# A change to a kernel

A Trainium2 kernel in Tile for eight cores. Each change is traced through the code before it is run; then its result is given, and at the end why.

## The inputs

From the reference program:

~~~python
kernel_name = 'mk_xattn_ffn_d1_seqx_r8_fcc498'
~~~

The reference program's inputs, by name, type and shape, before any split over the cores:

~~~text
x: bfloat16 [16, 128, 256]
ctx_512: bfloat16 [16, 128, 64]
L0_ffn_wg_router: bfloat16 [32, 256]
L0_ffn_w_gate: bfloat16 [32, 256, 176]
L0_ffn_w_up: bfloat16 [32, 256, 176]
L0_ffn_w_down: bfloat16 [32, 176, 256]
L0_ffn_ws_gate: bfloat16 [256, 352]
L0_ffn_ws_up: bfloat16 [256, 352]
L0_ffn_ws_down: bfloat16 [352, 256]
~~~

## The kernel

This version passes the check below.

~~~python
import numpy as np
import ml_dtypes
import concourse.bass as bass
import concourse.tile as tile
from concourse import mybir
from concourse.libnrt import get_dma_mask_from_physical, logical_to_physical_core_id, PhysicalAddress
_N_CORES = 8
BF = mybir.dt.bfloat16
F32 = mybir.dt.float32
ALU = mybir.AluOpType
ACTF = mybir.ActivationFunctionType
AX = mybir.AxisListType
NE = 32
CAP = 768.0
N_WARM = 18
IF_ENG = [mybir.EngineType.PE, mybir.EngineType.DVE, mybir.EngineType.Activation]
def input_shard_spec() -> dict[str, tuple]:
    return {
        "x": (("core_a", "core_b", "hbm"), None, None),
        "ctx_512": (("core_a", "core_b", "hbm"), None, None),
    }
def _const_table():
    p = np.arange(128)
    ident = np.eye(128)
    tri = (p[:, None] < p[None, :]).astype(np.float64)
    sel = np.zeros((128, 4, 128))
    for r in range(4):
        for q in range(128):
            sel[8 * r + q // 16, r, q] = 1.0
    cols = [ident, tri, sel.reshape(128, 512)]
    return np.concatenate(cols, axis=1).astype(ml_dtypes.bfloat16)
def _lt_table():
    t = np.zeros((8, 8, 128))
    for pid in range(8):
        t[pid, :pid, :] = 1.0
    return t.reshape(8, 1024).astype(ml_dtypes.bfloat16)
def kernel(tc: tile.TileContext, ins: dict, outs: list) -> None:
    nc = tc.nc
    out = outs[0]
    x, ctx = ins["x"], ins["ctx_512"]
    wr = ins["L0_ffn_wg_router"]
    wg, wu, wd = ins["L0_ffn_w_gate"], ins["L0_ffn_w_up"], ins["L0_ffn_w_down"]
    sg, su, sd = ins["L0_ffn_ws_gate"], ins["L0_ffn_ws_up"], ins["L0_ffn_ws_down"]
    ctab = nc.inline_tensor(_const_table(), name="ctab")
    ltab = nc.inline_tensor(_lt_table(), name="ltab")
    wt_dram = [nc.dram_tensor(f"wt_dram{b}", [NE, 128], BF) for b in range(2)]
    with (
        tc.sbuf_pool(name="const", bufs=1) as cp,
        tc.sbuf_pool(name="wts", bufs=1) as wp,
        tc.sbuf_pool(name="act", bufs=1) as ap,
        tc.sbuf_pool(name="rot", bufs=4) as rp,
        tc.psum_pool(name="ps", bufs=1) as pp,
    ):
        def order(insts):
            for prev, nxt in zip(insts, insts[1:]):
                tc.add_manual_dep(nxt.ins, prev.ins.name, mybir.DependencyInfo(
                    mybir.DependencyClass.NoSync, mybir.DependencyReason.DATA))
        def pa(shape, dt=F32):
            return pp.tile(shape, dt, tag="a", bufs=3, name="psa")
        def pm(shape, dt=F32):
            return pp.tile(shape, dt, tag="m", bufs=2, name="psm")
        qp = [ap.tile([128, 2, 4, 4, 32], BF, name=f"qp{b}") for b in range(2)]
        kp = ap.tile([128, 4, 4, 32], BF, name="kp")
        ones = cp.tile([128, 128], BF, name="ones")
        recv = [ap.tile([128, 7, 256], BF, name=f"recv{b}") for b in range(2)]
        vaug = ap.tile([128, 2, 8, 9], BF, name="vaug")
        warm = cp.tile([1, 1], F32, name="warm")
        mhalf = cp.tile([128, 1], F32, name="mhalf")
        nc.gpsimd.memset(mhalf[:], -0.5)
        nc.gpsimd.memset(kp[:], 0.0)
        nc.gpsimd.memset(vaug[:, :, :, 8:9], 1.0)
        nc.gpsimd.memset(kp[:, :, :, 8:9], 1.0)
        nc.vector.memset(warm[:], 0.0)
        nc.vector.memset(ones[:], 1.0)
        nc.vector.memset(qp[0][:], 0.0)
        nc.vector.memset(qp[1][:], 0.0)
        xs = ap.tile([128, 2, 256], BF, name="xs")
        nc.sync.dma_start(out=xs[:], in_=x[:, :, :].rearrange("b s e -> s b e"))
        cs = ap.tile([128, 2, 64], BF, name="cs")
        nc.scalar.dma_start(out=cs[:], in_=ctx[:, :, :].rearrange("b s e -> s b e"))
        ca = cp.tile([128, 128], BF, name="ca")
        nc.sync.dma_start(out=ca[:], in_=ctab[:, 0:128])
        nc.scalar.activation(warm[:], warm[:], ACTF.Exp)
        cb = cp.tile([128, 640], BF, name="cb")
        ident = ca[:, 0:128]
        tri = cb[:, 0:128]
        sel = cb[:, 128:640]
        wrs = cp.tile([NE, 256], BF, name="wrs")
        lt = cp.tile([1, 8, 128], BF, name="lt")
        pid = nc.sync.partition_id()
        wgt, wut = [], []
        for c in range(4):
            g_t = wp.tile([128, 8, 2, 176], BF, name=f"wg{c}")
            u_t = wp.tile([128, 8, 2, 176], BF, name=f"wu{c}")
            for h in range(2):
                lo = 8 * c + 4 * h
                for t_, w_ in ((g_t, wg), (u_t, wu)):
                    nc.sync.dma_start(
                        out=t_[:, 4 * h:4 * h + 4, :, :],
                        in_=w_[lo:lo + 4, :, :].rearrange("e (p k) f -> p e k f", k=2),
                    )
            wgt.append(g_t)
            wut.append(u_t)
            if c == 0:
                nc.sync.dma_start(out=cb[:], in_=ctab[:, 128:768])
                nc.sync.dma_start(out=wrs[:], in_=wr[:, :])
                nc.sync.dma_start(out=lt[:], in_=ltab[bass.ds(pid, 1), :].rearrange("o (r t) -> o r t", r=8))
        rgt = [wp.tile([128, 2, 3, 8, 16], BF, name=f"rg{c}") for c in range(4)]
        rut = [wp.tile([128, 2, 3, 8, 16], BF, name=f"ru{c}") for c in range(4)]
        sgt = wp.tile([128, 2, 384], BF, name="sgt")
        sut = wp.tile([128, 2, 384], BF, name="sut")
        sdt = wp.tile([128, 3, 256], BF, name="sdt")
        nc.sync.dma_start(out=sgt[:, :, 0:352], in_=sg[:, :].rearrange("(p k) f -> p k f", k=2))
        nc.sync.dma_start(out=sut[:, :, 0:352], in_=su[:, :].rearrange("(p k) f -> p k f", k=2))
        nc.sync.dma_start(out=sdt[:, 0:2, :], in_=sd[0:256, :].rearrange("(k p) d -> p k d", p=128))
        nc.sync.dma_start(out=sdt[0:96, 2, :], in_=sd[256:352, :])
        wdf = wp.tile([128, NE, 256], BF, name="wdf")
        wdr = wp.tile([128, 12, 256], BF, name="wdr")
        for c in range(4):
            nc.sync.dma_start(
                out=wdf[:, 8 * c:8 * c + 8, :],
                in_=wd[8 * c:8 * c + 8, 0:128, :].rearrange("e p d -> p e d"),
            )
        for e in range(NE):
            r, pc = divmod(e, 8)
            nc.sync.dma_start(
                out=wdr[16 * pc:16 * pc + 16, 3 * r:3 * r + 3, :],
                in_=wd[e, 128:176, :].rearrange("(j q) d -> q j d", j=3),
            )
        def bn(st, i, src):
            i_ = nc.vector.bn_stats(st[:, i, :], src)
            return i_
        def layernorm_stats(st, tag):
            mv = rp.tile([128, 2], F32, name="mv", tag=f"mv{tag}", bufs=2)
            ag0 = nc.vector.bn_aggr(mv[:], st[:])
            rs = rp.tile([128, 1], F32, name="rs", tag=f"rs{tag}", bufs=2)
            ve = rp.tile([128, 1], F32, name="ve", tag=f"ve{tag}", bufs=2)
            ag = nc.vector.tensor_scalar(ve[:], mv[:, 1:2], 1e-5, None, op0=ALU.add)
            pw = nc.gpsimd.tensor_tensor(rs[:], ve[:], mhalf[:], ALU.pow)
            return mv, rs, pw, ag
        ln1, bns = [], []
        for b in range(2):
            st = rp.tile([128, 1, 6], F32, name="st", tag="stq", bufs=2)
            bns.append(bn(st, 0, xs[:, b, :]))
            ln1.append(layernorm_stats(st, "q"))
        pool_seq = [ln1[0][2], ln1[1][2]]
        nc.scalar.copy(kp[:, :, :, 0:8], cs[:].rearrange("p b (j k d) -> p (b j) k d", j=2, k=4))
        nc.scalar.copy(vaug[:, :, :, 0:8], cs[:].rearrange("p b (k d) -> p b k d", k=8))
        sq = rp.tile([128, 16, 8], F32, name="sq", bufs=1)
        cv = cs[:].rearrange("p b (k d) -> p (b k) d", d=8)
        sq_i = nc.vector.tensor_tensor(sq[:], cv, cv, ALU.mult)
        kn = rp.tile([128, 16], F32, name="kn", bufs=1)
        kn_i = nc.vector.reduce_sum(kn[:], sq[:], axis=AX.X)
        kb = rp.tile([128, 16], BF, name="kb", bufs=1)
        kb_i = nc.vector.tensor_scalar(kb[:], kn[:], 110.0, None, op0=ALU.is_gt)
        kps = pm([128, 4, 128], BF)
        for i in range(4):
            nc.tensor.transpose(kps[:, i, :], kp[:, i].rearrange("p k d -> p (k d)"), ident)
        kT = ap.tile([128, 4, 128], BF, name="kT")
        nc.scalar.copy(kT[:], kps[:])
        fps = pm([1, 16])
        nc.tensor.matmul(fps[:], lhsT=ones[:, 0:1], rhs=kb[:], start=True, stop=True)
        flag = ap.tile([1, 1], mybir.dt.int32, name="flag")
        fl_i = nc.vector.tensor_reduce(flag[:], fps[:], axis=AX.X, op=ALU.max)
        qT = [[ap.tile([128, 4, 128], BF, name=f"qT{b}{j}") for j in range(2)] for b in range(2)]
        def q_transposes(b, ps):
            r_ = []
            for j in range(2):
                qps = ps([128, 4, 128], BF)
                for g in range(4):
                    nc.tensor.transpose(qps[:, g, :], qp[b][:, j, g].rearrange("p k d -> p (k d)"), ident)
                if j == 1 and b == 0:
                    nc.scalar.copy(qT[b][j][:], qps[:])
                else:
                    r_.append(nc.vector.tensor_copy(qT[b][j][:], qps[:]))
            return r_
        def subtract_max(b):
            for j in range(2):
                mxs = rp.tile([128, 4, 4], F32, name="mxs", bufs=2)
                for h in range(2):
                    S = pa([128, 2, 4, 128])
                    for k2 in range(2):
                        k = 2 * h + k2
                        for g in range(4):
                            nc.tensor.matmul(
                                S[:, k2, g, :], lhsT=qT[b][j][32 * k:32 * k + 8, g, :],
                                rhs=kT[32 * k:32 * k + 8, 2 * b + j, :], start=True, stop=True)
                    nc.vector.tensor_reduce(mxs[:, 2 * h:2 * h + 2, :], S[:], axis=AX.X, op=ALU.max)
                nc.vector.tensor_scalar(
                    qp[b][:, j, :, :, 8], mxs[:].rearrange("p k g -> p g k"), -1.0, None, op0=ALU.mult)
            q_transposes(b, pm)
        dve = [[], []]
        for b in range(2):
            for j in range(2):
                dve[b].append(nc.vector.tensor_scalar(
                    qp[b][:, j, :, :, 0:8],
                    xs[:, b, 128 * j:128 * j + 128].rearrange("p (k g d) -> p g k d", k=4, g=4),
                    ln1[b][0][:, 0:1], ln1[b][1][:], op0=ALU.subtract, op1=ALU.mult))
            if b == 0:
                dve[b] += q_transposes(b, pa)
                unsafe = nc.values_load(flag[0:1, 0:1], engines=IF_ENG, min_val=0, max_val=1)
            else:
                dve[b] += q_transposes(b, pm)
            with tc.If(unsafe > 0):
                subtract_max(b)
        order([bns[0], ln1[0][3], sq_i, bns[1], ln1[1][3]] + dve[0][0:2] + [kn_i, kb_i, dve[0][2], fl_i]
              + dve[1] + [nc.vector.memset(recv[b][:], 0.0) for b in range(2)])
        x1, xnT, los, ln2, dvs, t_is, av_is, warms = [], [], [], [], [], [], [], []
        for b in range(2):
            x1_ = ap.tile([128, 256], F32, name=f"x1_{b}")
            st = rp.tile([128, 2, 6], F32, name="st", tag="sth", bufs=2)
            dv = []
            for j in range(2):
                o = pm([128, 16, 9])
                for h in range(2):
                    t_ = pa([128, 2, 512])
                    for k2 in range(2):
                        k = 2 * h + k2
                        t_i = nc.tensor.matmul(
                            t_[:, k2, :], lhsT=kT[32 * k:32 * k + 9, 2 * b + j, :],
                            rhs=qT[b][j][32 * k:32 * k + 9].rearrange("p g s -> p (g s)"), start=True, stop=True)
                    t_is.append(t_i)
                    p_ = rp.tile([128, 8, 128], BF, name="p", tag="P", bufs=4)
                    last_exp = nc.scalar.activation(
                        p_[:].rearrange("p g s -> p (g s)"), t_[:].rearrange("p k s -> p (k s)"), ACTF.Exp,
                        scale=float(1.0 / np.sqrt(8.0)))
                    for i in range(8):
                        kk = 4 * j + 2 * h + i // 4
                        av_i = nc.tensor.matmul(o[:, 8 * h + i, :], lhsT=p_[:, i, :], rhs=vaug[:, b, kk, :], start=True, stop=True)
                    av_is.append(av_i)
                rc = rp.tile([128, 16, 1], F32, name="rc", bufs=2)
                cols = slice(128 * j, 128 * j + 128)
                dv.append(nc.vector.reciprocal(rc[:], o[:, :, 8:9]))
                at = rp.tile([128, 16, 8], F32, name="at", bufs=2)
                dv.append(nc.vector.tensor_tensor(at[:], o[:, :, 0:8], rc[:].to_broadcast([128, 16, 8]), ALU.mult))
                dv.append(nc.vector.tensor_tensor(
                    x1_[:, cols], at[:].rearrange("p h d -> p (h d)"), xs[:, b, cols], ALU.add))
                dv.append(bn(st, j, x1_[:, cols]))
            mv2, rs2, pw2, ag = layernorm_stats(st, "h")
            dv.append(ag)
            h_ = ap.tile([128, 256], BF, name=f"hi{b}")
            hi_i = nc.vector.tensor_scalar(h_[:], x1_[:], mv2[:, 0:1], rs2[:], op0=ALU.subtract, op1=ALU.mult)
            hps = pm([128, 8, 128], BF)
            for i in range(N_WARM if b == 0 else 0):
                warms.append(nc.tensor.transpose(hps[:, 2 + i % 6, :], ident, ident))
            for k in range(2):
                nc.tensor.transpose(hps[:, k, :], h_[:, k::2], ident)
            hT = ap.tile([128, 2, 128], BF, name=f"hT{b}")
            ht_i = nc.vector.tensor_copy(hT[:], hps[:, 0:2, :])
            xf = rp.tile([128, 256], F32, name="xf", bufs=2)
            xi = nc.gpsimd.tensor_scalar(xf[:], x1_[:], mv2[:, 0:1], rs2[:], op0=ALU.subtract, op1=ALU.mult)
            lo_ = rp.tile([128, 256], BF, name="lo", bufs=2)
            li = nc.gpsimd.tensor_tensor(lo_[:], xf[:], h_[:], ALU.subtract)
            x1.append(x1_)
            xnT.append(hT)
            los.append(lo_)
            ln2.append([pw2, xi, li])
            dvs.append((dv, hi_i, ht_i))
        order([av_is[3], warms[0]])
        order([t_is[5], warms[1]])
        order([warms[5], t_is[6], av_is[4], warms[6]])
        order([warms[11], t_is[7], av_is[5], warms[12]])
        def pack(c):
            for k in range(2):
                for d_, w_ in ((rgt[c], wgt[c]), (rut[c], wut[c])):
                    packs[c].append(nc.gpsimd.tensor_copy(d_[:, k], w_[:, :, k, 128:176].rearrange("p e (j q) -> p j e q", j=3)))
        packs = [[], [], [], []]
        for c in range(4):
            pack(c)
        order(pool_seq + packs[0] + ln2[0] + packs[1] + ln2[1] + packs[2] + packs[3])
        for t_ in (sgt, sut):
            nc.gpsimd.memset(t_[:, :, 352:384], 0.0)
        nc.gpsimd.memset(sdt[96:128, 2, :], 0.0)
        wrT = cp.tile([128, 2, NE], BF, name="wrT")
        wps = pm([128, 2, NE], BF)
        for k in range(2):
            nc.tensor.transpose(wps[:, k, :], wrs[:, k::2], ident[0:NE, 0:NE])
        wrt_i = nc.vector.tensor_copy(wrT[:], wps[:])
        masks, wgts = [], []
        NEG = -3.0e38
        def route(b):
            seq = []
            lps = pm([128, 2, 128], BF)
            for k in range(2):
                nc.tensor.transpose(lps[:, k, :], los[b][:, k::2], ident)
            loT = rp.tile([128, 2, 128], BF, name="loT", bufs=2)
            seq.append(nc.vector.tensor_copy(loT[:], lps[:]))
            lg = pm([128, NE])
            for i, src in enumerate((xnT[b], loT)):
                for k in range(2):
                    nc.tensor.matmul(lg[:], lhsT=src[:, k, :], rhs=wrT[:, k, :], start=(i + k == 0), stop=(i + k == 2))
            lc = rp.tile([128, NE + 2], F32, name="lc", bufs=2)
            nc.vector.memset(lc[:, NE:NE + 2], NEG)
            seq.append(nc.vector.tensor_copy(lc[:, 0:NE], lg[:]))
            m8 = rp.tile([128, 8], F32, name="m8", bufs=2)
            seq.append(nc.vector.max(m8[:], lc[:, 0:NE]))
            seq.append(nc.vector.memset(m8[:, 6:8], NEG))
            er = rp.tile([128, NE + 2], F32, name="er", bufs=2)
            seq.append(nc.vector.match_replace(er[:], m8[:], lc[:], -3.3e38))
            mk = ap.tile([128, NE], BF, name=f"mk{b}")
            seq.append(nc.vector.tensor_scalar(mk[:], er[:, 0:NE], -3.2e38, None, op0=ALU.is_lt))
            masks.append(mk)
            z = rp.tile([128, NE], F32, name="z", bufs=2)
            seq.append(nc.vector.tensor_scalar(z[:], lc[:, 0:NE], m8[:, 0:1], -1.0, op0=ALU.subtract, op1=ALU.add))
            sz = rp.tile([128, NE], F32, name="sz", bufs=2)
            si = nc.scalar.activation(sz[:], z[:], ACTF.Silu)
            order([last_exp, si])
            dz = rp.tile([128, NE], F32, name="dz", bufs=2)
            seq.append(nc.vector.tensor_tensor(dz[:], z[:], sz[:], ALU.subtract))
            seq.append(nc.vector.reciprocal(dz[:], dz[:]))
            ee = rp.tile([128, NE], F32, name="ee", bufs=2)
            seq.append(nc.vector.tensor_tensor(ee[:], sz[:], dz[:], ALU.mult))
            es = rp.tile([128, NE], F32, name="es", bufs=2)
            seq.append(nc.vector.tensor_tensor(es[:], ee[:], mk[:], ALU.mult))
            zz = rp.tile([128, 2], F32, name="zz", bufs=2)
            seq.append(nc.vector.reduce_sum(zz[:, 0:1], ee[:], axis=AX.X))
            seq.append(nc.vector.reduce_sum(zz[:, 1:2], es[:], axis=AX.X))
            den = rp.tile([128, 1], F32, name="den", bufs=2)
            seq.append(nc.vector.scalar_tensor_tensor(den[:], zz[:, 0:1], 1e-20, zz[:, 1:2], op0=ALU.mult, op1=ALU.add))
            rd = rp.tile([128, 1], F32, name="rd", bufs=2)
            seq.append(nc.vector.reciprocal(rd[:], den[:]))
            wt = ap.tile([128, NE], F32, name=f"wt{b}")
            seq.append(nc.vector.tensor_scalar(wt[:], es[:], rd[:], None, op0=ALU.mult))
            wgts.append(wt)
            return seq
        routes = [route(b) for b in range(2)]
        cps = pm([2, NE])
        for b in range(2):
            nc.tensor.matmul(cps[:], lhsT=ones[:, 0:2], rhs=masks[b][:], start=(b == 0), stop=(b == 1))
        cnt = ap.tile([2, NE], BF, name="cnt")
        cnt_i = nc.vector.tensor_copy(cnt[:], cps[:])
        allc = ap.tile([2, 8, NE], BF, name="allc")
        with tc.collective(replica_groups=[list(range(8))], shared_outs=[allc[:]], sems=1) as cc:
            inc = cc.remote_dma_broadcast_einops(allc[:], cnt[:], remote_sem=cc.sems[0], repeat="R p f -> S p R f")
            cc.wait_inc(cc.sems[0], inc, acquire=[allc[:]])
        tall = [ap.tile([128, 44, 128], BF, name=f"tall{b}") for b in range(2)]
        shh = [ap.tile([128, 3, 128], BF, name=f"shh{b}") for b in range(2)]
        def glu(b, n, gw, uw, dst):
            gu = pa([128, 2, 4, 128])
            g_, u_ = gu[:, 0], gu[:, 1]
            for i in range(n):
                for k in range(2):
                    nc.tensor.matmul(g_[:, i, :], lhsT=gw(i, k), rhs=xnT[b][:, k, :], start=(k == 0), stop=(k == 1))
            for i in range(n):
                for k in range(2):
                    nc.tensor.matmul(u_[:, i, :], lhsT=uw(i, k), rhs=xnT[b][:, k, :], start=(k == 0), stop=(k == 1))
            s_ = rp.tile([128, 4, 128], BF, name="s", tag="silu", bufs=4)
            si = nc.scalar.activation(s_[:, 0:n, :], g_[:, 0:n, :], ACTF.Silu)
            order([last_exp, si])
            return nc.vector.tensor_tensor(dst, s_[:, 0:n, :], u_[:, 0:n, :], ALU.mult)
        def gate_up(b):
            tm = []
            for c in range(4):
                for h in range(2):
                    tm.append(glu(b, 4,
                        lambda i, k: wgt[c][:, 4 * h + i, k, 0:128],
                        lambda i, k: wut[c][:, 4 * h + i, k, 0:128],
                        tall[b][:, 11 * c + 4 * h:11 * c + 4 * h + 4, :]))
                tm.append(glu(b, 3,
                    lambda i, k: rgt[c][:, k, i].rearrange("p e q -> p (e q)"),
                    lambda i, k: rut[c][:, k, i].rearrange("p e q -> p (e q)"),
                    tall[b][:, 11 * c + 8:11 * c + 11, :]))
            tm.append(glu(b, 3,
                lambda i, k: sgt[:, k, 128 * i:128 * i + 128],
                lambda i, k: sut[:, k, 128 * i:128 * i + 128],
                shh[b][:, :, :]))
            return tm
        tm = gate_up(0)
        r0, r1 = routes
        order(dvs[0][0] + [dvs[0][1], dvs[0][2]] + dvs[1][0] + tm[0:1] + [dvs[1][1]] + tm[1:2]
              + [dvs[1][2], wrt_i] + r0[0:1] + tm[2:3] + r0[1:7] + tm[3:4] + r1[0:1] + tm[4:5] + r1[1:7] + tm[5:6]
              + [cnt_i] + r0[7:11] + tm[6:7] + r0[11:] + r1[7:9] + tm[7:8] + r1[9:] + tm[8:])
        wbc, wrm = [], []
        for b in range(2):
            pos = pm([128, NE])
            nc.tensor.matmul(pos[:], lhsT=tri, rhs=masks[b][:], start=True, stop=False)
            if b == 1:
                nc.tensor.matmul(pos[:], lhsT=ones, rhs=masks[0][:], start=False, stop=False)
            for r in range(8):
                nc.tensor.matmul(pos[:], lhsT=lt[0:1, r, :], rhs=allc[0:1, r, :], start=False, stop=(r == 7))
            wm = rp.tile([128, NE], BF, name="wm", bufs=2)
            nc.vector.scalar_tensor_tensor(wm[:], pos[:], CAP - 0.5, wgts[b][:], op0=ALU.is_lt, op1=ALU.mult)
            wtp = pm([NE, 128], BF)
            nc.tensor.transpose(wtp[:], wm[:], ident)
            wT = rp.tile([NE, 128], BF, name="wT", bufs=2)
            nc.vector.tensor_copy(wT[:], wtp[:])
            nc.sync.dma_start(out=wt_dram[b][:, :], in_=wT[:])
            rps = pm([128, 4, 128])
            for r in range(4):
                nc.tensor.matmul(rps[:, r, :], lhsT=sel[0:NE, 128 * r:128 * r + 128], rhs=wT[:], start=True, stop=True)
            wr_ = ap.tile([128, 4, 128], BF, name=f"wrm{b}")
            nc.scalar.copy(wr_[:], rps[:])
            wb_ = ap.tile([128, NE, 128], BF, name=f"wbc{b}")
            nc.sync.dma_start(
                out=wb_[:].rearrange("p e t -> p (e t)"),
                in_=wt_dram[b][:, :].rearrange("e t -> (e t)").unsqueeze(0).to_broadcast([128, NE * 128]),
            )
            wbc.append(wb_)
            wrm.append(wr_)
        last_glu = gate_up(1)[-1]
        def down(b):
            y = pm([128, 256])
            for i in range(3):
                nc.tensor.matmul(y[:], lhsT=shh[b][:, i, :], rhs=sdt[:, i, :], start=(i == 0), stop=False)
            for c in range(4):
                t0 = 11 * c
                hh = rp.tile([128, 11, 128], BF, name="hh", bufs=3)
                h0 = nc.vector.tensor_tensor(hh[:, 0:8, :], tall[b][:, t0:t0 + 8, :], wbc[b][:, 8 * c:8 * c + 8, :], ALU.mult)
                h1 = nc.vector.tensor_tensor(
                    hh[:, 8:11, :], tall[b][:, t0 + 8:t0 + 11, :],
                    wrm[b][:, c:c + 1, :].to_broadcast([128, 3, 128]), ALU.mult)
                order([last_glu, h0])
                order([last_glu, h1])
                for i in range(11):
                    rhs = wdf[:, 8 * c + i, :] if i < 8 else wdr[:, 3 * c + i - 8, :]
                    nc.tensor.matmul(y[:], lhsT=hh[:, i, :], rhs=rhs, start=False, stop=(c == 3 and i == 10))
            f_ = ap.tile([128, 256], BF, name=f"fin{b}")
            nc.vector.tensor_tensor(f_[:], y[:], x1[b][:], ALU.add)
            return f_
        N_ENG = 16
        with tc.collective(replica_groups=[list(range(8))], shared_outs=[recv[0][:], recv[1][:]], sems=2) as oc:
            fins = []
            for b in range(2):
                f_ = down(b)
                fins.append(f_)
                nc.sync.dma_start(out=out[b, :, :], in_=f_[:])
                for arm in tc.SwitchCoreId([mybir.EngineType.Pool], n=128):
                    rank = arm.logical % 8
                    root_log = arm.logical - rank
                    if rank != 0:
                        dst = PhysicalAddress.from_phys(logical_to_physical_core_id(root_log))
                        mask = get_dma_mask_from_physical(arm.pa.phys, dst.phys)
                        oc.remote_dma(recv[b][:, rank - 1, :], f_[:], remote_sem=oc.sems[b],
                                      pid=dst.pnc, routing_id=dst.rid, dma_engine_mask=mask)
                    else:
                        oc.wait_entry_barrier(synchronizes=[recv[b][:]])
                        tot = sum(
                            get_dma_mask_from_physical(logical_to_physical_core_id(root_log + r), arm.pa.phys).bit_count()
                            for r in range(1, 8))
                        oc.wait_inc(oc.sems[b], tot, acquire=[recv[b][:]])
                nc.sync.dma_start(
                    out=out[2:16, :, :].rearrange("(r q) s d -> s r q d", q=2)[:, :, b, :],
                    in_=recv[b][:],
                )
~~~

## The check

Each version is built for the chip and then run in the instruction-level simulator with its race detector on. The run must end, and the outputs must be finite and agree with the reference within bounds. A version can fail by a data race, a semaphore race, a deadlock, NaN or inf, wrong values, a read of memory that it has not written, or a refusal by the build. The simulator fills memory that was never written with NaN and refuses most reads of bytes that still belong to an earlier tile. Tile gives a tile its slot at its first write; tiles of one tag take their slots in the order in which the code first writes them, while other ready work may be reordered; a deadlock over slots is found when the kernel is built.

## Change 1, to the kernel above

~~~diff
--- before.py
+++ after.py
@@ -12,7 +12,7 @@
 AX = mybir.AxisListType
 NE = 32
 CAP = 768.0
-N_WARM = 18
+N_WARM = 14
 IF_ENG = [mybir.EngineType.PE, mybir.EngineType.DVE, mybir.EngineType.Activation]
 def input_shard_spec() -> dict[str, tuple]:
     return {
@@ -163,18 +163,23 @@
         flag = ap.tile([1, 1], mybir.dt.int32, name="flag")
         fl_i = nc.vector.tensor_reduce(flag[:], fps[:], axis=AX.X, op=ALU.max)
         qT = [[ap.tile([128, 4, 128], BF, name=f"qT{b}{j}") for j in range(2)] for b in range(2)]
-        def q_transposes(b, ps):
+        def queries(b):
+            return [nc.vector.tensor_scalar(
+                qp[b][:, j, :, :, 0:8],
+                xs[:, b, 128 * j:128 * j + 128].rearrange("p (k g d) -> p g k d", k=4, g=4),
+                ln1[b][0][:, 0:1], ln1[b][1][:], op0=ALU.subtract, op1=ALU.mult) for j in range(2)]
+        def q_transposes(b, dst, ps):
             r_ = []
             for j in range(2):
                 qps = ps([128, 4, 128], BF)
                 for g in range(4):
                     nc.tensor.transpose(qps[:, g, :], qp[b][:, j, g].rearrange("p k d -> p (k d)"), ident)
                 if j == 1 and b == 0:
-                    nc.scalar.copy(qT[b][j][:], qps[:])
+                    nc.scalar.copy(dst[j][:], qps[:])
                 else:
-                    r_.append(nc.vector.tensor_copy(qT[b][j][:], qps[:]))
+                    r_.append(nc.vector.tensor_copy(dst[j][:], qps[:]))
             return r_
-        def subtract_max(b):
+        def subtract_max(b, src):
             for j in range(2):
                 mxs = rp.tile([128, 4, 4], F32, name="mxs", bufs=2)
                 for h in range(2):
@@ -183,33 +188,29 @@
                         k = 2 * h + k2
                         for g in range(4):
                             nc.tensor.matmul(
-                                S[:, k2, g, :], lhsT=qT[b][j][32 * k:32 * k + 8, g, :],
+                                S[:, k2, g, :], lhsT=src[j][32 * k:32 * k + 8, g, :],
                                 rhs=kT[32 * k:32 * k + 8, 2 * b + j, :], start=True, stop=True)
                     nc.vector.tensor_reduce(mxs[:, 2 * h:2 * h + 2, :], S[:], axis=AX.X, op=ALU.max)
                 nc.vector.tensor_scalar(
                     qp[b][:, j, :, :, 8], mxs[:].rearrange("p k g -> p g k"), -1.0, None, op0=ALU.mult)
-            q_transposes(b, pm)
-        dve = [[], []]
-        for b in range(2):
-            for j in range(2):
-                dve[b].append(nc.vector.tensor_scalar(
-                    qp[b][:, j, :, :, 0:8],
-                    xs[:, b, 128 * j:128 * j + 128].rearrange("p (k g d) -> p g k d", k=4, g=4),
-                    ln1[b][0][:, 0:1], ln1[b][1][:], op0=ALU.subtract, op1=ALU.mult))
-            if b == 0:
-                dve[b] += q_transposes(b, pa)
-                unsafe = nc.values_load(flag[0:1, 0:1], engines=IF_ENG, min_val=0, max_val=1)
-            else:
-                dve[b] += q_transposes(b, pm)
-            with tc.If(unsafe > 0):
-                subtract_max(b)
-        order([bns[0], ln1[0][3], sq_i, bns[1], ln1[1][3]] + dve[0][0:2] + [kn_i, kb_i, dve[0][2], fl_i]
-              + dve[1] + [nc.vector.memset(recv[b][:], 0.0) for b in range(2)])
+        dve = queries(0) + q_transposes(0, qT[0], pa)
+        unsafe = nc.values_load(flag[0:1, 0:1], engines=IF_ENG, min_val=0, max_val=1)
+        with tc.If(unsafe > 0):
+            subtract_max(0, qT[0])
+            q_transposes(0, qT[0], pm)
+            queries(1)
+            tmp = [rp.tile([128, 4, 128], BF, name=f"tmp{j}", bufs=1) for j in range(2)]
+            q_transposes(1, tmp, pm)
+            subtract_max(1, tmp)
+        order([bns[0], ln1[0][3], sq_i, bns[1], ln1[1][3]] + dve[0:2] + [kn_i, kb_i, dve[2], fl_i])
         x1, xnT, los, ln2, dvs, t_is, av_is, warms = [], [], [], [], [], [], [], []
         for b in range(2):
             x1_ = ap.tile([128, 256], F32, name=f"x1_{b}")
             st = rp.tile([128, 2, 6], F32, name="st", tag="sth", bufs=2)
             dv = []
+            if b == 1:
+                dq = queries(1) + q_transposes(1, qT[1], pm)
+                order(dq + [nc.vector.memset(recv[i][:], 0.0) for i in range(2)])
             for j in range(2):
                 o = pm([128, 16, 9])
                 for h in range(2):
@@ -256,10 +257,8 @@
             los.append(lo_)
             ln2.append([pw2, xi, li])
             dvs.append((dv, hi_i, ht_i))
-        order([av_is[3], warms[0]])
-        order([t_is[5], warms[1]])
-        order([warms[5], t_is[6], av_is[4], warms[6]])
-        order([warms[11], t_is[7], av_is[5], warms[12]])
+        order([av_is[3], t_is[6], av_is[4], warms[0]])
+        order([warms[6], t_is[7], av_is[5], warms[7]])
         def pack(c):
             for k in range(2):
                 for d_, w_ in ((rgt[c], wgt[c]), (rut[c], wut[c])):
~~~

### Trace

1. The diff, hunk by hunk.
- `N_WARM` goes from 18 to 14. This is the count of dummy transposes into `hps` (tag m) at b = 0.
- `queries(b)` is a new helper: two DVE writes of `qp[b][..., 0:8]`. `q_transposes` gains `dst`, and `subtract_max` gains `src` and loses its trailing transposes.
- The loop over b becomes one batch-0 sequence and one `tc.If`. The If body handles both batches and uses two new SBUF tiles, `tmp0` and `tmp1`. The first `order` list loses `dve[1]` and the `recv` memsets.
- At b = 1 of the attention loop, `queries(1) + q_transposes(1, qT[1], pm)` now runs. It takes two PSUM tiles of tag m. An `order` chains these with the `recv` memsets.
- Four `order` calls on `warms` become two, with new indices.

2. Indices of the first `order` list. `queries(0)` returns two instructions. `q_transposes(0, qT[0], pa)` returns only j = 0, because `if j == 1 and b == 0` sends the other to ScalarE without an append. `dve` therefore has three entries, and `dve[0:2]` and `dve[2]` match the old `dve[0][0:2]` and `dve[0][2]`. For b = 1 both j values append, so `dq` holds four DVE instructions before the two memsets. All are on one engine. `warms[7]` exists with 14 entries. No index error arises.

3. Does the If body read anything unwritten? `subtract_max(0, qT[0])` reads rows 32k to 32k+7 of `qT[0]`, which were written before the If. It then writes column 8 of `qp[0]`, and `q_transposes(0, qT[0], pm)` refreshes `qT[0]`. `queries(1)` writes columns 0:8 of `qp[1]`, with the rest zeroed by `nc.vector.memset(qp[1][:], 0.0)`. `tmp` is filled in full by copies of [128, 4, 128] before `subtract_max(1, tmp)` reads it. Column 8 of `qp[1]` then holds the negated maximum. The later `queries(1)` rewrites only 0:8, so it survives into `qT[1]`. On the untaken path column 8 is 0. The values hold either way.

4. Operands and space. Each `tmp` is 4·128·2 = 1024 bytes per partition, 2 KiB together, a small growth. The copies run PSUM to SBUF on DVE, and the transposes write bf16 PSUM in even, dense runs, which the Trainium skill's PSUM page allows. `recv` is still zeroed by DVE before the collective that shares it. Nothing fails here.

5. Tag m has `bufs=2`. First writes in code order around the attention loop:
- b = 0: `o` (j = 0), `o` (j = 1), then `hps` of batch 0.
- b = 1: `qps` (j = 0), `qps` (j = 1), `o` (j = 0), `o` (j = 1), `hps` of batch 1.
Before the change, the two `qps` tiles of batch 1 preceded both `o` tiles of batch 0. They now stand directly behind `hps` of batch 0.

6. Which instruction first writes `hps` of batch 0? The loop `warms.append(nc.tensor.transpose(hps[:, 2 + i % 6, :], ident, ident))` stands before `nc.tensor.transpose(hps[:, k, :], h_[:, k::2], ident)`. The first write is `warms[0]`.

7. What must `warms[0]` follow now? The lists gain one entry per (b, j, h). So index 3 is b0 j1 h1, 4 is b1 j0 h0, 5 is b1 j0 h1, 6 is b1 j1 h0 and 7 is b1 j1 h1. `order([av_is[3], t_is[6], av_is[4], warms[0]])` makes `warms[0]` follow `av_is[4]`, which follows `t_is[6]`. Both are batch-1 instructions.

8. What do those need?
- `t_is[6]` has `rhs=qT[b][j]` with b = 1, j = 1. `qT[1][1]` is written only by the DVE copy in `q_transposes(1, qT[1], pm)`, since the If body now writes batch 1 to `tmp`. That copy reads `qps` (j = 1), a tag-m tile.
- `av_is[4]` writes `o[:, 8 * h + i, :]` of batch 1, j = 0, another tag-m tile.

9. Can those tiles get slots before `hps`? Tiles of one tag are first written in code order. `qps` (b1, j0) comes right after `hps` of batch 0, so its first transpose must follow `warms[0]`. The chain closes: `warms[0]` after `av_is[4]` after `t_is[6]` after the copy to `qT[1][1]` after the transposes into `qps` after `warms[0]`. A second loop runs through `o` of batch 1: `av_is[4]` needs the slot that follows `hps`, yet `warms[0]` waits for `av_is[4]`.

10. Did the old lists have this loop? There `order([av_is[3], warms[0]])` tied the first write only to batch 0, and `order([t_is[5], warms[1]])` came after the slot was taken. `av_is[4]` gated `warms[6]`, not the first write. The old `qps` tiles of batch 1 were also served before `hps`. The old edges form no cycle; both moves together remove that.

11. Could the real transposes into `hps[:, 0:2]` take the slot instead? They stand behind the warm-ups in the code as writes to the same tile, and the first write in code order is `warms[0]`. This offers no escape.

12. Second list: `order([warms[6], t_is[7], av_is[5], warms[7]])` gates a later warm-up and adds no cycle of its own beyond the one above. The `dq` chain on DVE needs `qps` and so sits inside the same cycle.

13. Weighing. Values, operands, indices and memory close. The cycle in steps 7 to 9 holds on every schedule, as it consists of an explicit order edge, data dependences and the slot order of tag m. It is met when the kernel is built, before any simulated value. The forecast is a deadlock over slots of tag m, found at build time.

Verdict before the run: it deadlocks (chance of passing: 4 in 100).

### Result

The version deadlocked.

~~~text
concourse.bass_interp.DeadlockException: Deadlock detected!
Core 0, ins I-477, InstMatmult from kernel.py::246 deadlocked waiting for instruction I-530, InstMatmult from kernel.py::230 to start in instruction I-477
Core 0, ins I-478, InstMatmult from kernel.py::246 deadlocked waiting for instruction I-477, InstMatmult from kernel.py::246 to start in instruction I-478
Core 0, ins I-479, InstMatmult from kernel.py::246 deadlocked waiting for instruction I-477, InstMatmult from kernel.py::246 to start in instruction I-479
Core 0, ins I-481, InstMatmult from kernel.py::246 deadlocked waiting for instruction I-478, InstMatmult from kernels/tile_own_e
~~~

## Trying a fix

Steps 6 to 9 found this: I-477 at line 246 is `warms[0]`, I-530 at line 230 is likely `av_is[4]`; the message is cut after I-481. The repair tried here lets `warms[0]` take the slot after batch 0 and gates `warms[1]` instead.

~~~diff
--- before.py
+++ after.py
@@ -258,5 +258,6 @@
             ln2.append([pw2, xi, li])
             dvs.append((dv, hi_i, ht_i))
-        order([av_is[3], t_is[6], av_is[4], warms[0]])
+        order([av_is[3], warms[0]])
+        order([t_is[6], av_is[4], warms[1]])
         order([warms[6], t_is[7], av_is[5], warms[7]])
         def pack(c):
~~~

`warms[0]` now needs only batch 0, so `hps` takes its slot ahead of `qps`. While `hps` is held, both `qps` tiles and then `o` of batch 1 must pass through the other slot in turn. That works if a freed slot goes to the next tile, and would deadlock under strict rotation. The free-slot rule makes a pass likely; values and space do not change. Chance of passing: 82 in 100.

The patched version passed the check.

The run confirms that `hps` can take its slot through `warms[0]` while `warms[1]` still waits for `av_is[4]`; the patched version was not run on a chip. For the check the patch cures the fault. It gives up the gate of `warms[0]` behind batch 1 and the direct edge from `av_is[3]` to `t_is[6]`; `t_is[6]` and `av_is[4]` now gate `warms[1]`, and the second list stays. The printed code shows no other place to mend.

## Why change 1 failed

The deciding rule is the code-order slot rule given with the check: tiles of one tag are first written in the order in which the code writes them. The edge on the first write decides, since a later write to `hps` finds the slot already held. Before the change `order([av_is[3], warms[0]])` left that first write tied to batch 0 alone, and `av_is[4]` gated only `warms[6]`. The patched version leaves the first write free of batch 1 again.

On a chip. The build stops while the instructions are being ordered, so no program exists and nothing reaches a chip.

The trace in hindsight. Steps 7 to 9 decided it and hold. The printed message shows the edge that both loops of step 9 share, `warms[0]` waiting for `av_is[4]`; it is cut before it tells what `av_is[4]` waits for, so it does not choose between the loop through `qps` and the one through `o`. The patched version has neither, although `qps` of batch 1 still stands after `hps`, so that move needed no undoing. Step 10 goes too far where it says that both moves together remove the old freedom from a cycle: `o` of batch 1 stood after `hps` before the change too, so the new edge on `warms[0]` closes the loop through `o` by itself. Only the loop through `qps` needs both moves. Its pass also bears out the forecast's reading that a freed slot may go to the next tile in line. Recounted: eight entries in `av_is` and `t_is`, index 3 at b0 j1 h1, 4 at b1 j0 h0, 6 at b1 j1 h0; 14 warm-ups; four entries in `dq` before the memsets; 2 KiB of `tmp`. Nothing printed tells whether a run took the If branch, so its values rest on step 3 alone.

To carry over. When an edit moves tile allocations or changes manual order edges, list the first writes of each tag in code order and check that no first write is made to wait, directly or through data, for an instruction that needs a later tile of that tag.
